# A change to a kernel

A Trainium2 kernel in raw Bass. Each change is traced through the code before it is run; then its result is given, and at the end why.

## The inputs

The reference program's inputs, by name, type and shape:

~~~text
x: float32 [32, 64, 128]
ctx_1024: float32 [32, 64, 128]
mask_BxS2_bf1: bool [32, 64]
L0_xattn_sa_wq: float32 [128, 1024]
L0_xattn_sa_bq: float32 [1024]
L0_xattn_sa_wk: float32 [128, 1024]
L0_xattn_sa_bk: float32 [1024]
L0_xattn_sa_wv: float32 [128, 1024]
L0_xattn_sa_bv: float32 [1024]
L0_xattn_sa_wo: float32 [1024, 128]
L0_xattn_sa_bo: float32 [128]
L0_xattn_ca_wq: float32 [128, 1024]
L0_xattn_ca_bq: float32 [1024]
L0_xattn_ca_wk: float32 [128, 1024]
L0_xattn_ca_bk: float32 [1024]
L0_xattn_ca_wv: float32 [128, 1024]
L0_xattn_ca_bv: float32 [1024]
L0_xattn_ca_wo: float32 [1024, 128]
L0_xattn_ca_bo: float32 [128]
L0_xattn_ffn_w1: float32 [128, 512]
L0_xattn_ffn_b1: float32 [512]
L0_xattn_ffn_w2: float32 [512, 128]
L0_xattn_ffn_b2: float32 [128]
L0_xattn_ln1_g: float32 [128]
L0_xattn_ln1_b: float32 [128]
L0_xattn_ln2_g: float32 [128]
L0_xattn_ln2_b: float32 [128]
L0_xattn_ln3_g: float32 [128]
L0_xattn_ln3_b: float32 [128]
L1_xattn_Wq: float32 [128, 1024]
L1_xattn_Wk: float32 [128, 1024]
L1_xattn_Wv: float32 [128, 1024]
L1_xattn_Wo: float32 [1024, 128]
L1_xattn_ln_gamma: float32 [128]
L1_xattn_ln_beta: float32 [128]
~~~

## The kernel

This version passes the check below. Parts that the changes do not touch are left out, as marked.

~~~python
from contextlib import ExitStack
import numpy as np
import concourse.bass as bass
from concourse import mybir
ALU = mybir.AluOpType
ACT = mybir.ActivationFunctionType
F32 = mybir.dt.float32
F32R = mybir.dt.float32r
BF16 = mybir.dt.bfloat16
AX_X = mybir.AxisListType.X
B, S, E = 32, 64, 128
H, D = 16, 64
PAIRS = H // 2
UNITS = B // 2
CU = 2
CT = CU * 128
LAYERS = 3
N = LAYERS * UNITS
FFN = 512
FC = FFN // 128
HALF = PAIRS // 2
NEG = -1.0e30
BANKS = 4
FIRST, END = -2, N + 2
def projected(u):
    g = u // 2 + 1
    return g if g < N // 2 else None
def ffn_chunk(u):
    g = (u - 5) // 2
    return g if u % 2 and UNITS // 2 <= g < UNITS else None
def attends(u):
    return 0 <= u < N
def turns(u):
    return 0 <= u - 1 < N
def finishes(u):
    return 0 <= u - 2 < N
def rotary(u):
    return projected(u) is not None and projected(u) * 2 // UNITS == 2
def split_heads(u):
    return 2 * UNITS <= u < N
def heads_in_ring(u):
    return finishes(u) and u >= 2 * UNITS
def turned_in(u):
    return projected(u + 1) if u % 2 else projected(u)
def turn_in_step(g):
    return 2 * g - 3 if by_head(2 * g - 2) else 2 * g - 2
def split_in(u):
    g = projected(u + 1)
    return g if u % 2 and g is not None and g * CU < 2 * UNITS else None
def by_head(u):
    return attends(u) and rotary(u)
def defers(u):
    return by_head(u) and u > 2 * UNITS - 1
def masked_by_scalar(u):
    return u % 2 == 1 and 0 < u < 2 * UNITS - 1
def turned_by(u):
    return "AA" if by_head(u) or u >= N - 2 else "DD"
def rest_by_scalar(u):
    return by_head(u) and by_head(u + 1)
def gain_step(f):
    return f + 1 if f >= 2 * UNITS - 3 else f
def gained(u):
    return next((f for f in (u - 1, u) if ffn_chunk(f) is not None and gain_step(f) == u), None)
def fills(u):
    heads = [("O", b, "D" if u >= N and b else "A") for b in range(2)] if heads_in_ring(u) else []
    turn_in = [("T", 0, "AD")] if u % 2 == 0 and UNITS <= 2 * (u // 2 + 1) and projected(u) is not None and not by_head(u) else []
    values = [("V", j, "A") for j in range(2)] if attends(u) else []
    probabilities = [("P", j, turned_by(u)[j]) for j in range(2)] if turns(u) and not defers(u) else []
    deferred = [("PP", j, "A") for j in range(2)] if defers(u - 1) else []
    result = [("Y", 0, "D")] if finishes(u) else []
    project = []
    if projected(u) is not None:
        name = "K" if u % 2 else "Q"
        for j in range(4):
            project.append((name + "r", j, "D") if rotary(u) else (name, j, ("AAAD" if u == FIRST else "ADAD" if u < 0 else "AAAA")[j]))
    next_in = [("T", 0, "AD")] if u % 2 and by_head(u + 1) else []
    if by_head(u):
        ffn = [("FT", 0, "AD")], [("F1", 0, "A"), ("F1", 1, "A")], [("F2", 0, "D")]
        into, inside, outof = ffn if ffn_chunk(u) is not None else ([], [], [])
        if not heads:
            return into + project + result + values + inside + outof + probabilities + next_in
        return deferred + into + project[:2] + heads + project[2:] + values + inside + result + outof + probabilities + next_in
    if ffn_chunk(u) is not None:
        return [("FT", 0, "AD")] + values + probabilities + [("F1", 0, "A"), ("F1", 1, "A")] + project + [("F2", 0, "D")] \
            + result + next_in
    if u == N - 2:
        return deferred + values + heads + probabilities + result
    if u % 2:
        return heads + values + probabilities + project + result
    return deferred + heads + turn_in + values + probabilities + project[:3] + result + project[3:]
class Tally:
    def __init__(self, events):
        self.events = {u: [tuple(e) for e in events(u)] for u in range(FIRST, END)}
    def before(self, u):
        return sum(len(self.events[v]) for v in range(FIRST, u))
    def at(self, u, *event):
        return self.before(u) + self.events[u].index(event) + 1
FILL = Tally(lambda u: [(n, j) for n, j, _ in fills(u)])
EMPTY_A = Tally(lambda u: [(n, j) for n, j, who in fills(u) if "A" in who])
EMPTY_D = Tally(lambda u: [(n, j) for n, j, who in fills(u) if "D" in who])
ALL_FILLS = [(u, n, j, who) for u in range(FIRST, END) for n, j, who in fills(u)]
SCORED = Tally(lambda u: [()] if attends(u) else [])
SHIFTED = Tally(lambda u: [(0,), (1,)] if attends(u) and not by_head(u) else [])
MASKED_BANK = Tally(lambda u: [(0,), (1,)] if masked_by_scalar(u + 1) else [])
EXPED = Tally(lambda u: [(0,), (1,)] if attends(u) else [])
NORMED = Tally(lambda u: ([(0,)] if rest_by_scalar(u) else [(0,), (1,)]) if attends(u) else [])
NORMED_REST = Tally(lambda u: [()] if rest_by_scalar(u) else [])
WEIGHTED = Tally(lambda u: [()] if finishes(u) and not heads_in_ring(u) else [])
HEADED = Tally(lambda u: [(0,), (1,)] if finishes(u) and not heads_in_ring(u) else [])
def by_vector(u):
    return u == END - 1
def vector_steps(u):
    steps = []
    for name, at, *of in vector_order(u):
        if name == "max":
            steps += [("max", at)] + ([("eighth",)] if by_head(u) and not split_heads(u) and at else [])
        elif name == "sum":
            steps += [("sum",), ("recip",)] + ([] if split_heads(u) else [("rinv",)])
        elif name == "fstat":
            steps += [("fstat", 0), ("fstat", 1), ("fmv", 0), ("fmv", 1)]
        elif name in ("fgain", "fout"):
            steps += [(name, 0), (name, 1)]
        elif name == "empty" and fills(of[0] if of else u)[at][0] == "Y":
            y = of[0] if of else u
            steps += [("stat", y), ("mv", y)] + ([("gain",), ("out",)] if by_vector(u) else [])
    return steps
LN_STEPS = ["eps", "rstd", "mr", "scaled", "norm", "gain"]
def residual_steps(u):
    return [("rbias",), ("rbo",), ("res",)] if finishes(u) and u - 2 < 2 * UNITS else []
PSTEP = Tally(lambda u: residual_steps(u)
# ... lines 131 to 133 left out
def rotations(name, j):
    return (0, 1) if (name, j) == ("Kr", 3) else (1,)
ROTATED = Tally(lambda u: [(n, j, v) for n, j, _ in fills(u) if n[1:] == "r" for v in rotations(n, j)])
def stat_step(u):
    return N - 1 if u == N - 2 else u
def vector_order(u):
    emptied = [("empty", at) for at, (_, _, who) in enumerate(fills(u)) if "D" in who]
    if not attends(u):
        weights = [("weights", 0), ("weights", 1)]
        return weights + emptied if u == FIRST else emptied + weights[1:] if u < 0 else emptied
    before = [("norm", j, u - 1) for j in range(1 if rest_by_scalar(u - 1) else 2)] if by_head(u - 1) else []
    maxima = [("max", 0)] + ([] if split_heads(u) else [("max", 1)])
    fgain = [("fgain", 0)] if gained(u) is not None else []
    fout = [("fout", 0)] if ffn_chunk(u - 2) is not None else []
    names = [fills(u)[at][0] for _, at in emptied]
    def those(*wanted):
        return [e for e, n in zip(emptied, names) if n in wanted]
    weights, more_weights = [("weights", 0)], [("weights", 1)]
    ffn = those("F2")
    stat = [("fstat", 0)] if ffn else []
    if by_head(u):
        late, fout = (fout, []) if ffn else ([], fout)
        rotated, end = those("Qr", "Kr"), before + [("sum", 0)] + more_weights + late
        if not split_heads(u):
            return fout + fgain + maxima + those("FT") + rotated + those("Y") + end + ffn + those("T") + stat
        return fout + fgain + maxima + those("FT") + rotated + end + those("Y") + ffn + those("T") + stat
    if u == N - 2:
        return maxima + [("shift", 0), ("shift", 1)] + before + [("sum", 0)]
    if u == N - 1:
        late = [("empty", len(fills(N - 2)) - 1, N - 2)]
        return maxima + [("shift", 0), ("shift", 1)] + late + [("norm", 0, u - 1), ("norm", 1, u - 1), ("sum", 0),
                                                               ("norm", 0, u), ("norm", 1, u)] + those("Y")
    head = maxima + before + those("FT") + ([] if u % 2 else those("T")) + [("shift", 0), ("shift", 1)] + those("P")
    if by_head(u + 1):
        return head + [("sum", 0), ("norm", 0, u)] + weights + [("norm", 1, u)] + fout + ffn + those("Y") + more_weights + those("T") + stat
    if u % 2:
        return head + [("sum", 0), ("norm", 0, u), ("norm", 1, u)] + weights + fout + ffn + stat + fgain + those("Y")
    return head + [("sum", 0), ("norm", 0, u), ("norm", 1, u)] + weights + those("Y")
VSTEP = Tally(vector_steps)
def scalar_order(u):
    emptied = [(at, n, j) for at, (n, j, who) in enumerate(fills(u)) if "A" in who]
    first = ("PP",) if attends(u) and u >= N - 2 else ("PP", "O", "FT", "V")
    ahead = [e for e in emptied if e[1] in first or e[1] == "T" and u % 2 == 0]
    return ahead, [e for e in emptied if e not in ahead]
def build(nc, a, out):
    ctx = ExitStack()
    with ctx:
        def sb(name, shape, dt=F32):
            return ctx.enter_context(nc.sbuf_tensor(name, shape, dt))
        def psum(name):
            return ctx.enter_context(nc.psum_tensor(name, [128, 512], F32))
        def sem(name):
            return ctx.enter_context(nc.semaphore(name))
        X = sb("X", [128, UNITS, E])
# ... lines 188 to 194 left out
        w_lo = [sb(f"w{n}_lo", [128, H * D], F32R) for n in "qkv"]
        wo = sb("wo", [128, 2, PAIRS, E])
        w1_hi = sb("w1_hi", [128, FFN], F32R)
        w1_lo = sb("w1_lo", [128, FFN], F32R)
        w2 = sb("w2", [128, FC, E])
        columns = sb("columns", [128, 6 * PAIRS + FC])
# ... lines 201 to 206 left out
        eye_bf = sb("eye_bf", [128, 128], BF16)
# ... lines 208 to 218 left out
        headsT = sb("headsT", [128, PAIRS, 2, S])
# ... lines 220 to 235 left out
        x2T_lo = sb("x2T_lo", [128, CT], F32R)
        hT = sb("hT", [128, FC, CT])
        w1_raw = hT[:, 0:2, :].rearrange("e c f -> e (c f)")
        fres = sb("fres", [128, 2, E])
        fz = sb("fz", [128, 2, E])
# ... lines 241 to 243 left out
        ps_a = ctx.enter_context(nc.psum_tensor("ps_a", [128, 4, 512], F32))
# ... lines 245 to 283 left out
        def weight(layer, which):
            return a[prefix[layer] + (("w" if layer < 2 else "W") + which)]
        def rows(ap):
            return ap.partition_broadcast(128)
        N_CONST = 2
        EYES, CAUSAL, W1_SPLIT = 4, 7, 9
        MULTIPLIED = 4
        BIAS_STEPS = (1, 5)
        READY = 4
        FIRST_MASKED, FIRST_VALID, MASKED, FOLD = 2, 4, 6, 18
        VALID = {4: (0, slice(4, 10), 8), 5: (0, slice(10, 16), 10), 6: (1, slice(0, 8), 12), 7: (1, slice(8, 16), 14)}
        def parts_ready(layer, n):
            return layer + (2 if n < 2 else 1)
        def new_weights(u, after_input=False):
            if u < 0:
                return {(-2, False): (0, 0), (-2, True): (0, 1), (-1, True): (0, 2)}.get((u, after_input))
            return {(UNITS - 3, False): (1, 0), (UNITS - 2, False): (1, 1),
                    (2 * UNITS - 3, False): (2, 0), (2 * UNITS - 3, True): (2, 1), (2 * UNITS - 1, True): (2, 2)}\
                .get((u, after_input))
        def inputs_of(g):
            layer, place = g * CU // UNITS, g % (UNITS // CU)
            x = (xT_hi[:, g % 2, :, :], xT_lo[:, g % 2, :, :])
            return x, (cT_hi[:, place, :, :], cT_lo[:, place, :, :]) if layer else x
        def by_unit(columns):
            return columns.rearrange("e (u t) -> e u t", u=CU)
        def turned(j):
            a, b = (turn[:, j % 2, k, :].rearrange("d (h t) -> d h t", h=2) for k in range(2))
            return a, b[:, ::-1, :]
        def products(layer):
            return turn[:, layer, :, :].rearrange("d a (p e) -> d (a p) e", e=E)
        def ring(u, at):
            return ps_p[(FILL.before(u) + at) % BANKS]
        def head_bank(u, b):
            return ring(u, head_at(u) + b) if heads_in_ring(u) else ps_a[:, 2 + b, :]
        def head_at(u):
            return [n for n, _, _ in fills(u)].index("O")
        @block.sync
        def _(sp):
            tokens = a["x"].rearrange("(u b) s e -> (b s) u e", b=2)
            turned_x, context = (a[n].rearrange("e (g u t) -> e g u t", u=CU, t=2 * S) for n in ("x_turned", "ctx_turned"))
            first, second = slice(0, H * D // 2), slice(H * D // 2, H * D)
            sp.dma_start(raw[:, 0, :, :], turned_x[:, 0, :, :]).then_inc(raw_loaded[0], 16)
            for n in range(2):
                sp.dma_start(w_raw[n][:, first], weight(0, "qk"[n])[:, first]).then_inc(half_loaded[n], 16)
                sp.dma_start(w_raw[n][:, second], weight(0, "qk"[n])[:, second]).then_inc(w_loaded[n], 16)
            sp.dma_start(columns[:, :], a["columns"]).then_inc(first_loaded, 16)
            for b in range(2):
                sp.dma_start(mask_u8[64 * b:64 * b + 64, :, :, :], a["masks"][b].partition_broadcast(64)).then_inc(mask_loaded, 16)
            sp.dma_start(w_raw[2][:, :], weight(0, "v")).then_inc(w_loaded[2], 16)
            sp.dma_start(raw[:, 1, :, :], turned_x[:, 1, :, :]).then_inc(raw_loaded[1], 16)
            for layer in range(2):
                sp.dma_start(wo[:, layer, :, :], weight(layer, "o").rearrange("(p r) e -> r p e", r=128))\
                  .then_inc(wo_loaded, 16)
            sp.dma_start(raw[:, 2:UNITS // CU, :, :], turned_x[:, 2:UNITS // CU, :, :]).then_inc(raw_loaded[2], 16)
            sp.dma_start(across[:, :, :], rows(a["across"])).then_inc(const_loaded, 16)
            sp.dma_start(X[:, :, :], tokens).then_inc(x_loaded, 16)
            sp.dma_start(rope[:, :, :, :], a["rope"]).then_inc(const_loaded, 16)
            sp.dma_start(w1_raw, a["L0_xattn_ffn_w1"]).then_inc(w1_loaded, 16)
            sp.dma_start(w2[:, :, :], a["L0_xattn_ffn_w2"].rearrange("(c r) e -> r c e", r=128)).then_inc(w2_loaded, 16)
            result = out.rearrange("(u b) s e -> (b s) u e", b=2)
            for u in range(1, END + 1):
                if u in (1, UNITS + 1):
                    layer = u // UNITS
                    for n in range(3):
                        sp.wait_ge(w_ready[n], parts_ready(layer, n))
                        sp.dma_start(w_raw[n][:, :], weight(layer + 1, "qkv"[n])).then_inc(w_loaded[n], 16)
                if u == UNITS + 3:
                    sp.wait_ge(filled, FILL.at(UNITS + 1, "Y", 0))
                    sp.dma_start(wo[:, 0, :, :], weight(2, "o").rearrange("(p r) e -> r p e", r=128)).then_inc(wo_loaded, 16)
                if split_in(u) is not None and split_in(u) < UNITS // CU:
                    g = split_in(u)
                    if u == 1:
                        sp.wait_ge(first_split, 2)
                    sp.wait_ge(inputs_split, 2 * g)
                    of = slice(0 if u == 1 else g, g + 1)
                    sp.dma_start(raw[:, of, :, :], context[:, of, :, :]).then_inc(context_loaded, 16)
                done = u - 3
                if 2 * UNITS <= done < N:
                    if by_vector(u - 1):
                        sp.wait_ge(dve_step, VSTEP.at(u - 1, "out"))
                    else:
                        sp.wait_ge(pool_step, PSTEP.at(u - 1, "out", 0))
                    v = done % 2
                    sp.dma_start(result[:, done % UNITS:done % UNITS + 1, :], y_out[:, v:v + 1, :]).then_inc(stored[v], 16)
            for v in range(2):
                sp.wait_ge(stored[v], 16 * UNITS // 2)
        @block.tensor
        def _(pe):
            mm = nc.tensor.matmul
            def split_product(dst, w, x):
                mm(dst, w[0], x[0], start=True, stop=False)
                mm(dst, w[0], x[1], start=False, stop=False)
                return mm(dst, w[1], x[0], start=False, stop=True)
            def scores(u):
                par, v, layer = u // 2 % 2, u % 2, u // UNITS
                if by_head(u - 1):
                    pe.wait_ge(exped, EXPED.before(u))
                elif SHIFTED.before(u):
                    pe.wait_ge(shifted, SHIFTED.before(u))
                if layer == 2:
                    if u == 2 * UNITS:
                        pe.wait_ge(setup_dve, FOLD)
                        pe.wait_ge(headed, HEADED.before(u))
                    for i in range(4):
                        for b in range(2):
                            of = slice(32 * i, 32 * i + 32)
                            own = (i // 2) ^ b
                            m = mask[of, 1, u % UNITS, own:own + 1, :]
                            mm(ps_a[64 * b:64 * b + 64, i ^ b, 0:256], fold[of, :], m.broadcast_to([32, 4, S]),
                               start=True, stop=False, skip_group_check=True)
                    pe.wait_ge(rotated, ROTATED.at(u - 1 - v, "Kr", 3, v))
                    for quad in range(H // 4):
                        for half in range(2):
                            for i in range(4):
                                for b in range(2):
                                    t = (2 * v + b) * S
                                    of = slice(32 * i, 32 * i + 32)
                                    last = mm(ps_a[64 * b:64 * b + 64, i ^ b, 64 * quad:64 * quad + 64],
                                              qT[of, par, 2 * quad + half, t:t + S], kT[of, par, 2 * quad + half, t:t + S],
                                              start=False, stop=half == 1, skip_group_check=True)
                    last.then_inc(scored, 1)
                    return
                if masked_by_scalar(u):
                    pe.wait_ge(masked, MASKED_BANK.at(u - 1, 1))
                else:
                    for h in range(2):
                        for b in range(2):
                            of = slice(64 * h, 64 * h + 64)
                            m = mask[of, 0 if layer == 0 else 1, u % UNITS, h ^ b:(h ^ b) + 1, :]
                            mm(ps_a[64 * b:64 * b + 64, h ^ b, :], eye_bf[of, of], m.broadcast_to([64, 8, S]),
                               start=True, stop=False, skip_group_check=True)
                if v == 0:
                    out_of_bank(u - 1, "K", 2)
                    out_of_bank(u - 1, "K", 3)
                for p in range(PAIRS):
                    for h in range(2):
                        for b in range(2):
                            t = (2 * v + b) * S
                            of = slice(64 * h, 64 * h + 64)
                            last = mm(ps_a[64 * b:64 * b + 64, h ^ b, 64 * p:64 * p + 64],
                                      qT[of, par, p, t:t + S], kT[of, par, p, t:t + S],
                                      start=False, stop=True, skip_group_check=True)
                last.then_inc(scored, 1)
            def weight_values(u):
                w, last = u - 2, None
                for j in range(2):
                    if defers(u - 1):
                        out_of_bank(u, "PP", j)
                    else:
                        out_of_bank(u - 1, "P", j)
                if heads_in_ring(u):
                    for b in range(2):
                        bank_free(u, head_at(u) + b)
                for p in range(PAIRS):
                    for g in range(2):
                        for b in range(2):
                            c = g ^ b
                            of = slice(64 * g, 64 * g + 64)
                            q = 128 * (p % HALF) + 64 * b
                            before, last = last, mm(head_bank(u, b)[64 * c:64 * c + 64, 64 * p:64 * p + 64],
                                      vv[of, w % 2, c, p, :], probsT[of, p // HALF, q:q + 64],
                                      start=True, stop=True, skip_group_check=True)
                if heads_in_ring(u):
                    before.then_inc(filled, 1)
                    last.then_inc(filled, 1)
                else:
                    last.then_inc(weighted, 1)
            def out_of_bank(u, name, j):
                who = {(n, k): w for n, k, w in fills(u)}[name, j]
                if "A" in who:
                    pe.wait_ge(act_emptied, EMPTY_A.at(u, name, j))
                if "D" in who:
                    pe.wait_ge(dve_emptied, EMPTY_D.at(u, name, j))
            def bank_free(u, at):
                n = FILL.before(u) + at
                if n >= BANKS:
                    was_u, was_name, was_j, who = ALL_FILLS[n - BANKS]
                    if "A" in who:
                        pe.wait_ge(act_emptied, EMPTY_A.at(was_u, was_name, was_j))
                    if "D" in who:
                        pe.wait_ge(dve_emptied, EMPTY_D.at(was_u, was_name, was_j))
            def fill(u, at, name, j):
                bank = ring(u, at)
                bank_free(u, at)
                if name == "T":
                    g = turned_in(u)
# ... lines 470 to 474 left out
                    for k in range(CU):
                        last = nc.tensor.transpose(bank[:, 128 * k:128 * k + 128], X[:, first + k, :], eye[:, :])
                elif name == "V":
                    if j == 0 and u % UNITS == 0:
# ... lines 479 to 483 left out
                    w = [s[:, :].rearrange("e (p h d) -> e p h d", h=2, d=D)[:, :, j, :] for s in (w_hi[2], w_lo[2])]
                    mm(bank[:, :], x[0], w[0], start=True, stop=False)
                    mm(bank[:, :], x[0], w[1], start=False, stop=False)
                    last = mm(bank[:, :], x[1], w[0], start=False, stop=True)
                elif name in ("P", "PP"):
                    unit = u - len(name)
                    if rest_by_scalar(unit) and j == 1:
                        pe.wait_ge(normed_rest, NORMED_REST.at(unit))
                    else:
                        pe.wait_ge(normed, NORMED.at(unit, j))
                    for pp in range(HALF):
                        at_head = 2 * (HALF * j + pp)
                        last = nc.tensor.transpose(bank[:, 128 * pp:128 * pp + 128],
                                                   probs[:, unit % 2, at_head:at_head + 2, :].rearrange("q h k -> q (h k)"),
                                                   eye[:, :])
                elif name[0] in "QK":
                    n_w = "QK".index(name[0])
                    g = projected(u)
                    x = [s[:, :, 0:2 * S] for s in inputs_of(g)[n_w]]
# ... lines 503 to 506 left out
                    elif j == 0:
                        pe.wait_ge(act_emptied, EMPTY_A.at(turn_in_step(g), "T", 0))
                        pe.wait_ge(dve_emptied, EMPTY_D.at(turn_in_step(g), "T", 0))
                    if j == 0:
                        if g * CU % UNITS == 0:
                            pe.wait_ge(w_ready[n_w], parts_ready(g * CU // UNITS, n_w) - (1 if g == 0 else 0))
                    if (j, g) == (2, 0):
                        pe.wait_ge(w_ready[n_w], 2)
                    for k in range(2):
                        of = slice(256 * j + k, 256 * j + 256, 2) if name[1:] == "r" else slice(128 * (2 * j + k), 128 * (2 * j + k) + 128)
                        last = split_product(by_unit(bank[:, CT * k:CT * k + CT]),
                                             [s[:, of] for s in (w_hi[n_w], w_lo[n_w])], x)
                elif name == "Y":
                    if heads_in_ring(u):
                        for b in range(2):
                            out_of_bank(u, "O", b)
                    else:
                        pe.wait_ge(headed, HEADED.at(u, 1))
                    layer = (u - 2) // UNITS
                    if u - 2 in (0, 2 * UNITS):
                        pe.wait_ge(wo_loaded, 32 if layer < 2 else 48)
                    for p in range(PAIRS):
                        last = mm(bank[:, 0:E], headsT[:, p, :, :].rearrange("r b q -> r (b q)"), wo[:, layer % 2, p, :],
                                  start=(p == 0), stop=(p == PAIRS - 1))
                elif name == "FT":
                    pe.wait_ge(pool_step, PSTEP.at(u - 2, "out", 0))
                    for v in range(2):
                        k = (u - 5 + v) % 4
                        last = nc.tensor.transpose(bank[:, 128 * v:128 * v + 128], x2[:, k, :], eye[:, :])
                elif name == "F1":
                    if j == 0:
                        pe.wait_ge(setup_pool, W1_SPLIT)
                        pe.wait_ge(act_emptied, EMPTY_A.at(u, "FT", 0))
                        pe.wait_ge(dve_emptied, EMPTY_D.at(u, "FT", 0))
                    for k in range(2):
                        c = 2 * j + k
                        last = split_product(bank[:, CT * k:CT * k + CT],
                                             [s[:, 128 * c:128 * c + 128] for s in (w1_hi, w1_lo)],
                                             (x2T_hi[:, :], x2T_lo[:, :]))
                else:
                    pe.wait_ge(act_emptied, EMPTY_A.at(u, "F1", 1))
                    pe.wait_ge(w2_loaded, 16)
                    for v in range(2):
                        for c in range(FC):
                            last = mm(bank[:, E * v:E * v + E], hT[:, c, 128 * v:128 * v + 128], w2[:, c, :],
                                      start=(c == 0), stop=(c == FC - 1))
                last.then_inc(filled, 1)
            def bias_of_values(layer):
                pe.wait_ge(multiplied, MULTIPLIED * (layer + 1))
                mm(ps_a[:, 2 + layer, 0:E], valid[:, 2, 0:1].broadcast_to([128, 128]), products(layer)[:, 0, :],
                   start=True, stop=True).then_inc(bvwo_done, 1)
            def keep_clock(n):
                for _ in range(n):
                    mm(ps_a[:, 0, 0:128], eye[:, :], eye[:, :], start=True, stop=True)
            pe.wait_ge(setup_pool, EYES)
            keep_clock(8)
            for u in range(FIRST, END):
                if u in (0, READY):
                    pe.wait_ge(setup_dve, MASKED if u else FIRST_MASKED)
                if attends(u) and u != N - 1:
                    scores(u)
                if u - 1 in BIAS_STEPS:
                    pe.wait_ge(bvwo_read, BIAS_STEPS.index(u - 1) + 1)
                if finishes(u) and not heads_in_ring(u):
                    weight_values(u)
                for at, (name, j, _) in enumerate(fills(u)):
                    if (u, name, j) == (N - 2, "Y", 0):
                        scores(N - 1)
                    if (name, j) == ("O", 0):
                        weight_values(u)
                    elif name != "O":
                        fill(u, at, name, j)
                if u in BIAS_STEPS:
                    bias_of_values(BIAS_STEPS.index(u))
        @block.scalar
        def _(act):
            def empty(u, at, name, j):
                bank = ring(u, at)
                act.wait_ge(filled, FILL.before(u) + at + 1)
                if name == "O":
                    ins = nc.scalar.activation(headsT[:, :, j, :], bank[:, :].rearrange("r (p q) -> r p q", q=S), ACT.Copy)
                elif name == "T":
                    g = turned_in(u)
                    ins = nc.scalar.activation(inputs_of(g)[0][0][:, :, 0:2 * S], by_unit(bank[:, 0:CT]), ACT.Copy)
                elif name == "FT":
                    ins = nc.scalar.activation(x2T_hi[:, :], bank[:, 0:CT], ACT.Copy)
                elif name == "V":
                    if u == N - 2:
                        act.wait_ge(filled, FILL.at(u, "O", 1))
                    ins = nc.scalar.activation(vv[:, u % 2, j, :, :].rearrange("k p d -> k (p d)"), bank[:, :], ACT.Copy)
                elif name in ("P", "PP"):
                    ins = nc.scalar.activation(probsT[:, j, :], bank[:, :], ACT.Copy)
                elif name in ("Q", "K"):
                    g = projected(u)
                    to, bias = (qT, bq) if name == "Q" else (kT, bk)
                    for k in range(2):
                        p = 2 * j + k
                        ins = nc.scalar.activation(to[:, g % 2, p, :], bank[:, CT * k:CT * k + CT], ACT.Identity,
                                                   bias=bias[:, g * CU // UNITS, p:p + 1])
                elif name == "F1":
                    for k in range(2):
                        c = 2 * j + k
                        ins = nc.scalar.activation(hT[:, c, :], bank[:, CT * k:CT * k + CT], ACT.Relu,
                                                   bias=b1[:, c:c + 1])
                ins.then_inc(act_emptied, 1)
            def heads_out(u):
                act.wait_ge(weighted, WEIGHTED.at(u))
                for b in range(2):
                    nc.scalar.activation(headsT[:, :, b, :], head_bank(u, b).rearrange("r (p q) -> r p q", q=S), ACT.Copy)\
                      .then_inc(headed, 1)
            def exponentials(u, j):
                if j == 0 and defers(u - 1):
                    act.wait_ge(filled, FILL.at(u, "PP", 1))
                if by_head(u):
                    act.wait_ge(dve_step, VSTEP.at(u, "max", 0) if split_heads(u) else VSTEP.at(u, "eighth"))
                    for n in range(8 * j, 8 * j + 8):
# ... lines 623 to 625 left out
                        else:
                            scale, bank, k = float(D) ** -0.5, n % 2, n // 2
                            at = PAIRS * bank + k
                        ins = nc.scalar.activation(probs[:, u % 2, n, :], ps_a[:, bank, 64 * k:64 * k + 64], ACT.Exp,
                                                   bias=top[:, at:at + 1], scale=scale)
                    ins.then_inc(exped, 1)
                    return
                act.wait_ge(shifted, SHIFTED.at(u, j))
# ... lines 634 to 639 left out
            def put_masks(u):
                act.wait_ge(setup_dve, FIRST_MASKED if u < READY else MASKED)
                m = mask[:, u // UNITS, u % UNITS, 0:1, :].broadcast_to([128, PAIRS, S])
                for j in range(2):
                    act.wait_ge(shifted, SHIFTED.at(u - 1, j))
                    nc.scalar.activation(ps_a[:, j, :].rearrange("q (p k) -> q p k", k=S), m, ACT.Copy).then_inc(masked, 1)
            def normalise_rest(u):
                act.wait_ge(dve_step, VSTEP.at(u, "recip" if split_heads(u) else "rinv"))
                factor = inv if split_heads(u) else rinv
                for n in range(8, 16):
                    ins = nc.scalar.activation(probs[:, u % 2, n, :], probs[:, u % 2, n, :], ACT.Copy,
                                               scale=factor[:, u % 2, n:n + 1])
                ins.then_inc(normed_rest, 1)
            def split_high(u, after_input=False):
                if new_weights(u, after_input) is None:
                    return
                layer, n = new_weights(u, after_input)
                if layer == 0 and n < 2:
                    act.wait_ge(half_loaded[n], 16)
                    nc.scalar.activation(w_hi[n][:, 0:H * D // 2], w_raw[n][:, 0:H * D // 2], ACT.Copy).then_inc(w_hi_ready[n], 1)
                    act.wait_ge(w_loaded[n], 16)
                    nc.scalar.activation(w_hi[n][:, H * D // 2:H * D], w_raw[n][:, H * D // 2:H * D], ACT.Copy)\
                      .then_inc(w_hi_ready[n], 1)
                    return
                act.wait_ge(w_loaded[n], 16 * (layer + 1))
                if layer:
                    if not after_input:
                        act.wait_ge(filled, FILL.before(u))
                    else:
                        act.wait_ge(filled, FILL.at(u, "K", 3) if n == 1 else FILL.at(u, "V", 1))
                ins = nc.scalar.activation(w_hi[n][:, :], w_raw[n][:, :], ACT.Copy)
                ins.then_inc(w_hi_ready[n], 1)
            for u in range(FIRST, END):
                if u != FIRST:
                    split_high(u)
                if u == 2:
                    act.wait_ge(const_loaded, 16 * N_CONST)
                if by_head(u):
                    if finishes(u) and not heads_in_ring(u):
                        heads_out(u)
                    waiting = list(range(2))
                    for at, (name, j, who) in enumerate(fills(u)):
                        if "A" not in who:
                            continue
                        while waiting and ((name, j) == ("V", 0) or (name, j) == ("O", 0) and len(waiting) == 2):
                            exponentials(u, waiting.pop(0))
                        empty(u, at, name, j)
                        if (name, j) == (("F1", 1) if ffn_chunk(u) is not None else ("V", 1)):
                            split_high(u, after_input=True)
                            if by_head(u - 1):
                                normalise_rest(u - 1)
                    continue
                ahead, behind = scalar_order(u)
                if u == FIRST:
                    act.wait_ge(raw_loaded[0], 16)
                    nc.scalar.activation(xT_hi[:, 0, :, 0:2 * S], raw[:, 0, :, :], ACT.Copy).then_inc(first_split, 1)
                    split_high(u)
                    split_high(u, after_input=True)
                    act.wait_ge(first_loaded, 16)
                if finishes(u) and not heads_in_ring(u):
                    heads_out(u)
                for at, name, j in ahead:
# ... lines 702 to 707 left out
                for at, name, j in behind:
                    empty(u, at, name, j)
                    if (name, j) == ("K", 3) or (name, j, u) == ("K", 2, -1):
                        split_high(u, after_input=True)
                if u in BIAS_STEPS:
                    layer = BIAS_STEPS.index(u)
                    act.wait_ge(bvwo_done, layer + 1)
                    nc.scalar.activation(bvwo[:, layer, :], ps_a[:, 2 + layer, 0:E], ACT.Copy).then_inc(bvwo_read, 1)
        @block.vector
        def _(dve):
            V = nc.vector
            def empty(u, at):
                name, j, _ = fills(u)[at]
                bank = ring(u, at)
                if name[1:] == "r":
                    if j >= 2:
# ... lines 724 to 730 left out
                if name == "T":
                    g = turned_in(u)
                    hi, lo = inputs_of(g)[0]
                    ins = V.tensor_tensor(lo[:, :, 0:2 * S], by_unit(bank[:, 0:CT]), hi[:, :, 0:2 * S].bitcast(F32),
                                          ALU.subtract)
                elif name == "FT":
                    ins = V.tensor_tensor(x2T_lo[:, :], bank[:, 0:CT], x2T_hi[:, :].bitcast(F32), ALU.subtract)
                elif name in ("Q", "K"):
                    g = projected(u)
                    to, bias = (qT, bq) if name == "Q" else (kT, bk)
                    for k in range(2):
                        p = 2 * j + k
                        ins = V.tensor_scalar(to[:, g % 2, p, :], bank[:, CT * k:CT * k + CT],
                                              bias[:, g * CU // UNITS, p:p + 1], None, ALU.add)
                elif name[1:] == "r":
                    ins = V.tensor_tensor(turn[:, j % 2, :, :].rearrange("d a (h b t) -> d a h b t", h=2, t=S),
                                          bank[:, None, :].broadcast_to([128, 2, 512])
                                          .rearrange("d a (h b t) -> d a h b t", h=2, t=S),
                                          rope[:, "QK".index(name[0]), :, None, :].broadcast_to([128, 4, 4, S])
                                          .rearrange("d (a h) b t -> d a h b t", a=2), ALU.mult)
                elif name == "P":
                    ins = V.tensor_copy(probsT[:, j, :], bank[:, :])
                elif name == "O":
                    ins = V.tensor_copy(headsT[:, :, j, :], bank[:, :].rearrange("r (p q) -> r p q", q=S))
                elif name == "F2":
                    if ffn_chunk(u - 2) is not None:
                        dve.wait_ge(dve_step, VSTEP.at(u, "fout", 1))
                    dve.wait_ge(pool_step, PSTEP.at(u, "fres"))
                    ins = V.tensor_tensor(fz[:, :, :], bank[:, 0:2 * E].rearrange("t (v e) -> t v e", v=2),
                                          fres[:, :, :], ALU.add)
                elif name == "Y":
                    add, unit = res[:, None, :], (u - 2) % UNITS
                    if residual_steps(u):
                        dve.wait_ge(pool_step, PSTEP.at(u, "res"))
                    else:
                        dve.wait_ge(pool_step, PSTEP.at(u - 2, "out", 0))
                        add = X[:, unit:unit + 1, :]
                    ins = V.tensor_tensor(z[:, u % 2:u % 2 + 1, :], bank[:, None, 0:E], add, ALU.add)
                ins.then_inc(dve_emptied, 1)
                if name == "Y":
                    dve.wait_ge(dve_emptied, EMPTY_D.at(u, "Y", 0))
# ... lines 772 to 784 left out
            def ffn_stats(u):
                dve.wait_ge(dve_emptied, EMPTY_D.at(u, "F2", 0))
                for v in range(2):
                    V.bn_stats(fstat[:, v, :], fz[:, v, :]).then_inc(dve_step, 1)
                for v in range(2):
                    dve.wait_ge(dve_step, VSTEP.at(u, "fstat", v))
                    V.bn_aggr(fmv[:, v, :], fstat[:, v, :]).then_inc(dve_step, 1)
            def ffn_gain(u):
                for v in range(2):
                    dve.wait_ge(dve_step, VSTEP.at(gained(u), "fmv", v))
                    V.scalar_tensor_tensor(fz[:, v, :], fz[:, v, :], fmv[:, v, 0:1], gain[:, 2, :],
                                           ALU.subtract, ALU.mult).then_inc(dve_step, 1)
            def ffn_out(u):
                f = u - 2
                dve.wait_ge(pool_step, PSTEP.at(f, "frstd"))
                for v in range(2):
                    dve.wait_ge(dve_step, VSTEP.at(gain_step(f), "fgain", v))
                    V.scalar_tensor_tensor(X[:, (f - 5 + v) % UNITS, :], fz[:, v, :], frstd[:, v:v + 1], shift_[:, 2, :],
                                           ALU.mult, ALU.add).then_inc(dve_step, 1)
            def score_heads(u, j):
                if split_heads(u):
                    return ps_a[:, 2 * j:2 * j + 2, 0:256].rearrange("q m (f k) -> q m f k", k=S)
                return ps_a[:, j, :].rearrange("q (p k) -> q p k", k=S)
            def maximum(u, j):
                dve.wait_ge(scored, SCORED.at(u))
                if split_heads(u):
                    V.tensor_reduce(top[:, :].rearrange("q (m f) -> q m f", m=4),
                                    ps_a[:, :, 0:256].rearrange("q m (f k) -> q m f k", k=S), AX_X, ALU.max,
                                    negate=by_head(u)).then_inc(dve_step, 1)
                else:
                    V.tensor_reduce(top[:, PAIRS * j:PAIRS * j + PAIRS], score_heads(u, j), AX_X, ALU.max)\
                     .then_inc(dve_step, 1)
                    if by_head(u) and j == 1:
                        dve.wait_ge(dve_step, VSTEP.at(u, "max", 1))
                        V.tensor_scalar(top[:, :], top[:, :], -float(D) ** -0.5, None, ALU.mult).then_inc(dve_step, 1)
# ... lines 820 to 834 left out
            def sums(u):
                beside_exponentials(u)
                dve.wait_ge(exped, EXPED.at(u, 1))
                V.tensor_reduce(total[:, :], probs[:, u % 2, :, :], AX_X, ALU.add).then_inc(dve_step, 1)
                dve.wait_ge(dve_step, VSTEP.at(u, "sum"))
                V.reciprocal(inv[:, u % 2, :], total[:, :]).then_inc(dve_step, 1)
                if split_heads(u):
                    return
                dve.wait_ge(dve_step, VSTEP.at(u, "recip"))
                unit = u % UNITS
                V.tensor_scalar(rinv[:, u % 2, :], inv[:, u % 2, :], valid[:, u // UNITS, unit:unit + 1], None, ALU.mult)\
                 .then_inc(dve_step, 1)
            def normalise(u, j):
                if j == 0:
                    dve.wait_ge(dve_step, VSTEP.at(u, "recip" if split_heads(u) else "rinv"))
                p = probs[:, u % 2, 8 * j:8 * j + 8, :]
                factor = inv if split_heads(u) else rinv
                V.tensor_tensor(p, p, factor[:, u % 2, 8 * j:8 * j + 8, None].broadcast_to([128, 8, S]), ALU.mult)\
                 .then_inc(normed, 1)
# ... lines 854 to 867 left out
            def masks(units):
                V.tensor_scalar(mask[:, 1, units, :, :], mask_u8[:, units, :, :], -NEG, NEG, ALU.mult, ALU.add)\
                 .then_inc(setup_dve, 1)
            def causal_masks(units, ready):
                dve.wait_ge(setup_dve, ready)
                n = units.stop - units.start
                V.tensor_tensor(mask[:, 0, units, :, :].rearrange("q u b k -> q (u b) k"),
                                mask[:, 1, units, :, :].rearrange("q u b k -> q (u b) k"),
                                causal[:, None, :].broadcast_to([128, 2 * n, S]), ALU.min).then_inc(setup_dve, 1)
            def keys_at_all(kind, units, masked, count):
                dve.wait_ge(setup_dve, masked)
                V.tensor_reduce(valid[:, kind, units], mask[:, kind, units, 0, :], AX_X, ALU.max).then_inc(setup_dve, 1)
                dve.wait_ge(setup_dve, count - 1)
                V.tensor_scalar(valid[:, kind, units], valid[:, kind, units], NEG / 2, None, ALU.is_gt).then_inc(setup_dve, 1)
                dve.wait_ge(setup_dve, count)
            def beside_exponentials(u):
# ... lines 884 to 892 left out
                elif u == 8:
                    for i in range(4):
                        of = slice(32 * i, 32 * i + 32)
                        V.tensor_copy(fold[of, :].rearrange("r (two c) -> r two c", two=2),
                                      eye_bf[of, None, of].broadcast_to([32, 2, 32])).then_inc(setup_dve, 1)
            def before_m1():
                dve.wait_ge(mask_loaded, 32)
                dve.wait_ge(setup_pool, CAUSAL)
                masks(slice(0, READY))
                causal_masks(slice(0, READY), FIRST_MASKED - 1)
# ... lines 903 to 932 left out
        def _(pool):
            G = nc.gpsimd
            def chain(u, *event):
                pool.wait_ge(pool_step, PSTEP.at(u, *event))
            def settled(u, *event):
                if PSTEP.at(u, *event) > 1:
                    pool.wait_ge(pool_step, PSTEP.at(u, *event) - 1)
            def repeat(g):
                for part in inputs_of(g)[1]:
                    last = G.tensor_copy(part[:, :, 2 * S:3 * S], part[:, :, 0:S].bitcast(F32))
                last.then_inc(repeated, 1)
            def split_inputs(u):
                g = split_in(u)
# ... lines 946 to 960 left out
            def rotate(u, groups):
                for j in groups:
                    name, to = ("Kr", kT) if u % 2 else ("Qr", qT)
                    pool.wait_ge(dve_emptied, EMPTY_D.at(u, name, j))
                    parts = rotations(name, j)
                    for v in parts:
                        of = slice(128 * v, 128 * v + 128) if len(parts) == 2 else slice(0, CT)
                        G.tensor_tensor(to[:, projected(u) % 2, 2 * j:2 * j + 2, of], *[t[:, :, of] for t in turned(j)],
                                        ALU.add).then_inc(rotated, 1)
# ... lines 970 to 982 left out
            def bias_products(layer):
                pool.wait_ge(first_loaded, 16)
                pool.wait_ge(wo_loaded, 32)
                t, done = products(layer), MULTIPLIED * layer
                G.tensor_tensor(t, wo[:, layer, :, :], bv[:, layer, :, None].broadcast_to([128, PAIRS, E]), ALU.mult)\
                 .then_inc(multiplied, 1)
                for k, n in enumerate((4, 2, 1)):
                    pool.wait_ge(multiplied, done + k + 1)
                    G.tensor_tensor(t[:, 0:n, :], t[:, 0:n, :], t[:, n:2 * n, :], ALU.add).then_inc(multiplied, 1)
            def split_values():
                pool.wait_ge(filled, FILL.at(UNITS - 1, "V", 1))
                pool.wait_ge(w_loaded[2], 32)
                G.tensor_copy(w_hi[2][:, :], w_raw[2][:, :]).then_inc(w_hi_ready[2], 1)
                pool.wait_ge(w_hi_ready[2], parts_ready(1, 2))
                G.tensor_tensor(w_lo[2][:, :], w_raw[2][:, :], w_hi[2][:, :].bitcast(F32), ALU.subtract).then_inc(w_ready[2], 1)
# ... lines 998 to 1047 left out
            def before_2():
                pool.wait_ge(w1_loaded, 16)
                G.tensor_copy(w1_hi[:, :], w1_raw).then_inc(setup_pool, 1)
                pool.wait_ge(setup_pool, W1_SPLIT - 1)
                G.tensor_tensor(w1_lo[:, :], w1_raw, w1_hi[:, :].bitcast(F32), ALU.subtract).then_inc(setup_pool, 1)
                pool.wait_ge(const_loaded, 16 * N_CONST)
                pool.wait_ge(x_loaded, 16)
                pool.wait_ge(bvwo_read, 1)
            G.memset(eye[:, :], 0.0).then_inc(setup_pool, 1)
            G.memset(eye_bf[:, :], 0.0).then_inc(setup_pool, 1)
            pool.wait_ge(setup_pool, 2)
            for t in (eye, eye_bf):
# ... lines 1060 to 1077 left out
_INS = ['x', 'ctx_1024', 'mask_BxS2_bf1',
# ... lines 1079 to 1084 left out
def rotary_tables():
    inv_freq = (1.0 / 10000.0 ** (np.arange(0, D, 2, dtype=np.float32) / np.float32(D))).astype(np.float32)
    angle = np.arange(S, dtype=np.float32)[None, :] * np.tile(inv_freq, 4)[:, None]
    cos, sin = np.cos(angle).astype(np.float32), np.sin(angle).astype(np.float32)
    keys = np.stack([cos, cos, sin, -sin], axis=1)
    return np.ascontiguousarray(np.stack([keys * np.float32(D ** -0.5), keys], axis=1))
def kernel(**inputs):
# ... lines 1092 to 1107 left out
    aps = {name: nc.dram_tensor("in_" + name, v.shape, mybir.dt.from_np(v.dtype), kind="ExternalInput").ap()
           for name, v in arrays.items()}
    out = nc.dram_tensor("out_0", (B, S, E), F32, kind="ExternalOutput").ap()
# ... lines 1111 to 1114 left out
~~~

## The check

Each version is built for the chip and then run in the instruction-level simulator with its race detector on. The run must end, and the outputs must be finite and agree with the reference within bounds. A version can fail by a data race, a semaphore race, a deadlock, NaN or inf, wrong values, a read of memory that it has not written, or a refusal by the build. The simulator fills memory that was never written with NaN and refuses most reads of bytes that still belong to an earlier tile. The race detector takes semaphore waits and drains, with what follows from them, as order. Queue order serves between TensorE's matmuls and transposes, except in the row-tile case below; on another engine it does not order a compute instruction's write after an earlier compute instruction's read, whatever the distance. It also counts as data races, when nothing orders them, two engines on one PSUM bank and 32-partition quadrant, reads included; two matmuls from different row tiles of one tiling mode into one bank and quadrant; and two Pool instructions in which different Q7 cores both read or both write the same 16 partitions, the cores being counted from each operand's start partition. A wait on an engine's compute instruction covers its earlier compute instructions. Most reads of SBUF or PSUM bytes last written under another tensor's name are refused, padding included.

## Change 1, to the kernel above

~~~diff
--- before.py
+++ after.py
@@ -62,7 +62,7 @@
 def gained(u):
     return next((f for f in (u - 1, u) if ffn_chunk(f) is not None and gain_step(f) == u), None)
 def fills(u):
-    heads = [("O", b, "D" if u >= N and b else "A") for b in range(2)] if heads_in_ring(u) else []
+    heads = [("O", b, "D" if u >= N and b else "A") for b in range(2)] if heads_in_ring(u) and u < END - 1 else []
     turn_in = [("T", 0, "AD")] if u % 2 == 0 and UNITS <= 2 * (u // 2 + 1) and projected(u) is not None and not by_head(u) else []
     values = [("V", j, "A") for j in range(2)] if attends(u) else []
     probabilities = [("P", j, turned_by(u)[j]) for j in range(2)] if turns(u) and not defers(u) else []
@@ -85,6 +85,8 @@
             + result + next_in
     if u == N - 2:
         return deferred + values + heads + probabilities + result
+    if u == END - 2:
+        return heads + probabilities + [("OO", b, "AD"[b]) for b in range(2)] + result
     if u % 2:
         return heads + values + probabilities + project + result
     return deferred + heads + turn_in + values + probabilities + project[:3] + result + project[3:]
@@ -108,7 +110,7 @@
 WEIGHTED = Tally(lambda u: [()] if finishes(u) and not heads_in_ring(u) else [])
 HEADED = Tally(lambda u: [(0,), (1,)] if finishes(u) and not heads_in_ring(u) else [])
 def by_vector(u):
-    return u == END - 1
+    return u >= END - 2
 def vector_steps(u):
     steps = []
     for name, at, *of in vector_order(u):
@@ -314,9 +316,15 @@
         def ring(u, at):
             return ps_p[(FILL.before(u) + at) % BANKS]
         def head_bank(u, b):
-            return ring(u, head_at(u) + b) if heads_in_ring(u) else ps_a[:, 2 + b, :]
+            return ring(head_step(u), head_at(u) + b) if heads_in_ring(u) else ps_a[:, 2 + b, :]
+        def head_step(u):
+            return END - 2 if u == END - 1 else u
+        def head_name(u):
+            return "OO" if u == END - 1 else "O"
         def head_at(u):
-            return [n for n, _, _ in fills(u)].index("O")
+            return [n for n, _, _ in fills(head_step(u))].index(head_name(u))
+        def heads_of(u):
+            return hT[:, :, :].rearrange("r c (two b q) -> r (c two) b q", two=2, b=2) if u == END - 1 else headsT
         @block.sync
         def _(sp):
             tokens = a["x"].rearrange("(u b) s e -> (b s) u e", b=2)
@@ -374,6 +382,10 @@
                 mm(dst, w[0], x[0], start=True, stop=False)
                 mm(dst, w[0], x[1], start=False, stop=False)
                 return mm(dst, w[1], x[0], start=False, stop=True)
+            def fill_wait(n):
+                for k in range(n):
+                    of = slice(64 * (k % 2), 64 * (k % 2) + 64)
+                    mm(ps_a[of, 3, 0:8], eye_bf[of, of], eye_bf[of, 0:8], start=True, stop=True, skip_group_check=True)
             def scores(u):
                 par, v, layer = u // 2 % 2, u % 2, u // UNITS
                 if by_head(u - 1):
@@ -412,6 +424,8 @@
                             m = mask[of, 0 if layer == 0 else 1, u % UNITS, h ^ b:(h ^ b) + 1, :]
                             mm(ps_a[64 * b:64 * b + 64, h ^ b, :], eye_bf[of, of], m.broadcast_to([64, 8, S]),
                                start=True, stop=False, skip_group_check=True)
+                if u in (0, 2):
+                    fill_wait(32)
                 if v == 0:
                     out_of_bank(u - 1, "K", 2)
                     out_of_bank(u - 1, "K", 3)
@@ -433,7 +447,7 @@
                         out_of_bank(u - 1, "P", j)
                 if heads_in_ring(u):
                     for b in range(2):
-                        bank_free(u, head_at(u) + b)
+                        bank_free(head_step(u), head_at(u) + b)
                 for p in range(PAIRS):
                     for g in range(2):
                         for b in range(2):
@@ -519,14 +533,16 @@
                 elif name == "Y":
                     if heads_in_ring(u):
                         for b in range(2):
-                            out_of_bank(u, "O", b)
+                            out_of_bank(head_step(u), head_name(u), b)
                     else:
                         pe.wait_ge(headed, HEADED.at(u, 1))
                     layer = (u - 2) // UNITS
                     if u - 2 in (0, 2 * UNITS):
                         pe.wait_ge(wo_loaded, 32 if layer < 2 else 48)
                     for p in range(PAIRS):
-                        last = mm(bank[:, 0:E], headsT[:, p, :, :].rearrange("r b q -> r (b q)"), wo[:, layer % 2, p, :],
+                        if (u, p) == (END - 2, HALF):
+                            weight_values(END - 1)
+                        last = mm(bank[:, 0:E], heads_of(u)[:, p, :, :].rearrange("r b q -> r (b q)"), wo[:, layer % 2, p, :],
                                   start=(p == 0), stop=(p == PAIRS - 1))
                 elif name == "FT":
                     pe.wait_ge(pool_step, PSTEP.at(u - 2, "out", 0))
@@ -574,7 +590,7 @@
                         scores(N - 1)
                     if (name, j) == ("O", 0):
                         weight_values(u)
-                    elif name != "O":
+                    elif name not in ("O", "OO"):
                         fill(u, at, name, j)
                 if u in BIAS_STEPS:
                     bias_of_values(BIAS_STEPS.index(u))
@@ -583,8 +599,9 @@
             def empty(u, at, name, j):
                 bank = ring(u, at)
                 act.wait_ge(filled, FILL.before(u) + at + 1)
-                if name == "O":
-                    ins = nc.scalar.activation(headsT[:, :, j, :], bank[:, :].rearrange("r (p q) -> r p q", q=S), ACT.Copy)
+                if name in ("O", "OO"):
+                    ins = nc.scalar.activation(heads_of(u + len(name) - 1)[:, :, j, :],
+                                               bank[:, :].rearrange("r (p q) -> r p q", q=S), ACT.Copy)
                 elif name == "T":
                     g = turned_in(u)
                     ins = nc.scalar.activation(inputs_of(g)[0][0][:, :, 0:2 * S], by_unit(bank[:, 0:CT]), ACT.Copy)
@@ -750,8 +767,8 @@
                                           .rearrange("d (a h) b t -> d a h b t", a=2), ALU.mult)
                 elif name == "P":
                     ins = V.tensor_copy(probsT[:, j, :], bank[:, :])
-                elif name == "O":
-                    ins = V.tensor_copy(headsT[:, :, j, :], bank[:, :].rearrange("r (p q) -> r p q", q=S))
+                elif name in ("O", "OO"):
+                    ins = V.tensor_copy(heads_of(u + len(name) - 1)[:, :, j, :], bank[:, :].rearrange("r (p q) -> r p q", q=S))
                 elif name == "F2":
                     if ffn_chunk(u - 2) is not None:
                         dve.wait_ge(dve_step, VSTEP.at(u, "fout", 1))
~~~

### Trace

1. The diff, hunk by hunk.
- `fills`, `heads`: no "O" fills at u = 49 (N = 48, END = 50).
- `fills`, u = 48: two "OO" fills in the `ps_p` ring, emptied by "A" and "D"; `FILL`, `EMPTY_A` and `EMPTY_D` shift.
- `by_vector`: true for 48 and 49; touches `VSTEP`, `dve_step`, the store waits.
- `head_bank`, `head_step`, `head_name`, `head_at`, `heads_of`: step 49's heads use step 48's banks and a view of `hT`.
- `fill_wait`: new matmuls into `ps_a[of, 3, 0:8]` from `eye_bf`.
- `scores`: `fill_wait(32)` at u = 0 and 2.
- `weight_values`: `bank_free` takes `head_step(u)`.
- Y fill: waits on "OO"; `weight_values(49)` inserted at p = 4 of step 48; reads `heads_of(u)`.
- PE loop skips "OO".
- ScalarE and VectorE `empty` handle "OO".

2. `fill_wait`, tiles. For k = 0, `of` = 0:64: operands start at SBUF partition 0, output at PSUM partition 0. For k = 1, `of` = 64:128 for both. The Trainium skill, "TensorE: Matmul & The Clock Gate", states that the row of the tile follows the operands' start partition and the column follows the output's. The tiles are (0,0) and (64,64), as for the mask matmuls with h = b. Do two row tiles meet in one bank and quadrant? Row tile 0 writes quadrants 0-1 of bank 3, row tile 64 quadrants 2-3, so among themselves they are disjoint. `eye_bf` is written before `pe.wait_ge(setup_pool, EYES)`. Eight fp32 columns in one bank are legal. `start=True` clears bits only in bank 3, while the masks and scores sit in banks `h ^ b` in {0, 1}.

3. Other users of bank 3. `head_bank(u, 1)` is `ps_a[:, 3, :]` when heads are not in the ring. `finishes(u)` begins at u = 2. In the PE loop `scores(2)` precedes `weight_values(2)`, so no reader of bank 3 exists before either `fill_wait`. `bias_of_values(0)` at u = 1 writes bank 2; `bias_of_values(1)` writes bank 3 only at u = 5. No ScalarE or VectorE access to bank 3 overlaps `fill_wait`.

4. The next PE writer of bank 3: `weight_values(2)`. For b = 1, `c = g ^ b`: g = 0 gives c = 1, operands `of` = 0:64 (row tile 0), output partitions 64:128 of bank 3; g = 1 gives c = 0, row tile 64, output partitions 0:64. `fill_wait` wrote partitions 0:64 from row tile 0 and 64:128 from row tile 64. So each half of bank 3 is now written by the other row tile, both with K = 64, M = 64, the same tiling mode. The Trainium skill, "PSUM — Partial Sum Buffer", says different row tiles may not access one bank at once and software must synchronise them; the check withdraws queue order across row tiles. A wait or an explicit drain is needed to order the two writes as they stand.

5. Is `fill_wait` at u = 0 covered? `last.then_inc(scored, 1)` at u = 0 covers earlier PE work. VectorE waits `scored` in `maximum(0, j)`, then shifts; `scores(1)` waits `shifted >= SHIFTED.before(1)` = 2. That chain orders the first `fill_wait` before everything from u = 1 on.

6. Is `fill_wait` at u = 2 covered? The only PE increment between it and `weight_values(2)` is `scored` reaching 3. The PE waits in that stretch:
- `out_of_bank(1, "K", 2)` and `(1, "K", 3)`: before the score matmuls, on step-1 fills.
- `pe.wait_ge(bvwo_read, 1)` (u − 1 = 1 is in `BIAS_STEPS`): ScalarE's copy at the end of its step 1, after `bvwo_done` from PE step 1.
- `out_of_bank(1, "P", j)`: `turned_by(1)` = "DD", so `dve_emptied` for the P empties in `vector_order(1)`, which follow `("max", j)` of u = 1 and `scored` = 2 only.
- `bank_free` is skipped since `heads_in_ring(2)` is false.
None of these follows from `scored` = 3. In the old code the scores of a step write banks 0-1 and the heads banks 2-3 when they are not in the ring, so no such order was needed within a step, and earlier bank 3 writes came from the same row tile per half. With the change, `ps_a[0:64, 3, 0:8]` (row tile 0) and `ps_a[0:64, 3, 64:128]` or `0:64` (row tile 64) are unordered, as are the mirror pair on 64:128. At p = 0 the very bytes overlap. The 32 score matmuls in between give distance but no order under the stated rule.

7. Step 48 fills. Order: O0, O1, P0, P1, OO0, OO1, Y at = 0..6; with n0 = `FILL.before(48)`, banks (n0 + at) % 4. PE increments `filled`: O0, O1, P0, P1, then inside the Y fill `weight_values(49)` gives OO0, OO1, then Y's last matmul. This matches the list. Y uses the bank of P0 (at 6 against 2), freed by `bank_free`; OO0 and OO1 use the banks of O0 and O1, so the open Y group at p = 0..3 is in another bank than the `start=True` head matmuls.

8. Waits in `weight_values(49)`. `defers(48)` is false, so `out_of_bank(48, "P", j)`; `turned_by(48)` = "AA". ScalarE at u = 48 does not attend: `first` = ("PP","O","FT","V"), ahead O0, behind P0, P1, OO0. P empties wait only for P fills, already issued. `bank_free(48, 4)` waits O0 (A), `(48, 5)` waits O1 (D). VectorE order: O1, OO1, Y, each after its fill in PE order. No cycle in the printed lines. `probsT` is overwritten by P(48) empties after `filled` of P, which follows `weight_values(48)` on PE. `vv` slot 47 % 2 = 1 was emptied by ScalarE before P(48), covered by the `act_emptied` wait.

9. `heads_of(49)`. `hT` is [128, 4, 256]; the view is (c two) = 8, b = 2, q = 64, same shape as `headsT`, under the name `hT`. `u + len("OO") − 1` = 49. Both halves are written by OO0 and OO1 before Y(49) waits on them. The last F2 reads of `hT` precede these fills on PE and are covered by `filled`. ScalarE writes b = 0 and VectorE b = 1, disjoint bytes, from different banks. Step 49 fills reduce to Y alone: `turns(49)` is false; its bank is P1's, freed by `bank_free`.

10. `by_vector(48)`. `vector_steps(48)` gains ("gain",) and ("out",); the store at u = 49 waits `VSTEP.at(48, "out")`. The VectorE layer-norm tail, the `PSTEP` events and the Pool steps that depend on `by_vector` are left out, so `y_out` ordering and `PSTEP.at(47, "out", 0)` cannot be traced here.

11. Weighing. The tail changes close on printed lines or rest on unseen ones, and they come late. The row-tile pair of step 6 arises at u = 2, in every schedule, since no wait chain exists; it depends only on printed lines and the check's stated rule. The remaining doubt is how far the detector tracks row-tile conflicts across intervening matmuls. The forecast is a data race on `ps_a` bank 3 between `fill_wait` and `weight_values(2)`.

Verdict before the run: it fails with a data race (chance of passing: 22 in 100).

### Result

The version failed with a data race.

~~~text
PsumBankConflict: PSUM bank conflict (core 0): PE WRITE(ps_a) and the earlier PE WRITE(ps_a) both use PSUM bank 3, partitions 64-95, and nothing orders them: the earlier instruction is PE instruction #261 and engine PE is only synchronized with PE instructions through #225. PSUM collision: two Tensor Engine matmuls from different row tiles (stationary operands at SBUF partitions 64 and 0, tiling mode 64x64) write the same PSUM bank quadrant (partitions 64-127 and 64-127) without ordering. The PE array runs different row tiles of one tiling mode concurrently; on trn2 this is NRT error 1004 (PSUM_COLLISION) at 4 or more fp32 columns per matmul and silently wrong sums at 1-2 columns.
Prior Instruction I-434 :  PE Matmult out=[dt.float32@ps_a_set+132608:[[2048, 64], [1, 8]]] in=[dt.bfloat16@eye_bf_set+8192:[[128, 64], [1, 8]], dt.bfloat16@eye_bf_set+8256:[[128, 64], [1, 64]]] start_tensor_calc=True stop_tensor_calc=True tile_size=(64, 64) tile_position=(64, 64) 
Current Instruction I-473 :  PE Matmult out=[dt.float32@ps_a_set+132608:[[2048, 64], [1, 64]]] in=[dt.float32@probsT_set+64:[[1024, 64], [1, 64]], dt.float32@vv_set+512:[[2048, 64], [1, 64]]] start_tensor_calc=True stop_tensor_calc=True tile_size=(64, 64) tile_position=(0, 64) 
~~~

## Trying a fix

Step 6 found this: prior I-434 is `fill_wait(32)` at k odd, tile (64, 64); current I-473 is `weight_values(2)`, b = 1, g = 0, tile (0, 64), both in bank 3. Each half needs one row tile, so `fill_wait` must write the half opposite its operands.

~~~diff
--- before.py
+++ after.py
@@ -386,5 +386,6 @@
                 for k in range(n):
                     of = slice(64 * (k % 2), 64 * (k % 2) + 64)
-                    mm(ps_a[of, 3, 0:8], eye_bf[of, of], eye_bf[of, 0:8], start=True, stop=True, skip_group_check=True)
+                    to = slice(64 - 64 * (k % 2), 128 - 64 * (k % 2))
+                    mm(ps_a[to, 3, 0:8], eye_bf[of, of], eye_bf[of, 0:8], start=True, stop=True, skip_group_check=True)
             def scores(u):
                 par, v, layer = u // 2 % 2, u % 2, u // UNITS
~~~

Row tile 0 now writes partitions 64:128 of bank 3 and row tile 64 writes 0:64, exactly as `weight_values` does for b = 1, so queue order serves. The matmul count, waits and tallies are unchanged, and no reader uses bank 3 earlier. The remaining risk is a fault hidden behind this one in the left-out VectorE tail for step 48, where `by_vector` now holds; the printed tail lines close, so a pass is more likely. Chance of passing: 80 in 100.

The patched version passed the check.

The run confirms that with `fill_wait` and `weight_values(2)` writing each half of bank 3 from one row tile, the data race is gone and no second fault shows; the patched version was not run on a chip. The patch cures the fault by placement, adds no wait, and keeps both `fill_wait(32)` calls. The try's "must" is too strong: a semaphore chain from the filler to `weight_values(2)` would also order the pair. The forecast's risk in the VectorE tail rested on left-out lines. The tail hunks passed only as part of the whole.

## Why change 1 failed

The rule comes from the check: queue order serves between TensorE's matmuls and transposes, except in the row-tile case: two matmuls from different row tiles of one tiling mode into one bank and quadrant race unless something else orders them. Before the change nothing wrote bank 3 before `weight_values(2)`, so these lines needed no order there.

Harm on a chip is not settled: a real overlap at 8 columns raises error 1004, but 32 score matmuls lie between, and the Trainium skill, "TensorE: Matmul & The Clock Gate", says that matmuls complete in program order.

The trace in hindsight. Steps 4 and 6 decided it. Step 6 overstates with "the scores of a step write banks 0-1": that holds for layers 0 and 1, while layer 2 writes bank `i ^ b`, 0 to 3; u = 2 is unaffected. The same sentence's "earlier bank 3 writes came from the same row tile per half" is also wrong: before `weight_values(2)` the old code had no bank 3 write, and `bias_of_values(1)` at u = 5 writes all 128 partitions of that bank with a full-height matmul. Steps 5 and 6 leaned on partly left-out lines (the shift, ScalarE's step), and step 10 could not be traced. The message settles step 11's doubt: the detector tracks the conflict across intervening matmuls. The patched version keeps the tail of steps 7 to 10, and no fault showed in it.

To carry over. When adding filler matmuls on a partial tile into an idle PSUM bank, find the TensorE writes to that bank and quadrant before and after it, and compare the operands' start partitions. If the row tile differs within one tiling mode, write the filler from the same row tile as the other write, move it to another bank or quadrant, put an explicit drain on TensorE between the two, or check that a semaphore chain runs from an increment that covers the earlier of the two to a PE wait before the later one, at every call site.
